# Reworked tail of the image pipeline: last-image path with its own term buffer, merged inverse transform in PSUM, and reordered final rounds on all engines

A Trainium2 kernel in raw Bass, reviewed for correctness before it was run.

## The reference

~~~python
import numpy as np
import jax
import jax.numpy as jnp
def _softmax(x, axis=-1):
    return jax.nn.softmax(x, axis=axis)
def _gelu(x):
    return jax.nn.gelu(x, approximate=True)
def _silu(x):
    return jax.nn.silu(x)
def _sigmoid(x):
    return jax.nn.sigmoid(x)
def _layernorm(x, axis=-1, eps=1e-05):
    m = jnp.mean(x, axis=axis, keepdims=True)
    v = jnp.var(x, axis=axis, keepdims=True)
    return (x - m) / jnp.sqrt(v + eps)
def _scatter_add(tgt, idx, src, axis=0):
    return tgt.at[idx].add(src)
def _segment_sum(src, seg, n):
    return jax.ops.segment_sum(src, seg, n)
kernel_name = 'mk_conv_preact_d2_conv_nchw512_r4_cc65c7'
def setup_inputs(seed: int=0):
    np.random.seed(seed)
    _w = jnp.asarray
    def _rec_inputs():
        import jax
        import jax.numpy as jnp
        _gk = jax.random.key(seed)
        x = -7.109e-05 + 0.9999 * jax.random.normal(jax.random.fold_in(_gk, 1), (32, 128, 16, 16), jnp.float32)
        return x
    x = _rec_inputs()
    def _L0_conv_setup():
        import jax, jax.numpy as jnp
        import numpy as np
        GRID_SIZE = 5
        SPLINE_ORDER = 3
        GRID_RANGE = (-6.0, 6.0)
        def make_grid(in_features):
            h = (GRID_RANGE[1] - GRID_RANGE[0]) / GRID_SIZE
            g = np.arange(-SPLINE_ORDER, GRID_SIZE + SPLINE_ORDER + 1, dtype=np.float32) * h + GRID_RANGE[0]
            return jnp.asarray(np.tile(g[None, :], (in_features, 1)))
        def b_splines(x, grid):
            xg = x[:, :, None]
            bases = ((xg >= grid[:, :-1]) & (xg < grid[:, 1:])).astype(x.dtype)
            for k in range(1, SPLINE_ORDER + 1):
                left = (xg - grid[:, :-(k + 1)]) / (grid[:, k:-1] - grid[:, :-(k + 1)]) * bases[:, :, :-1]
                right = (grid[:, k + 1:] - xg) / (grid[:, k + 1:] - grid[:, 1:-k]) * bases[:, :, 1:]
                bases = left + right
            return bases
        def kan_linear(x, grid, base_w, spline_w, scaler):
            base_out = jax.nn.silu(x) @ base_w.T
            bases = b_splines(x, grid)
            sw = spline_w * scaler[:, :, None]
            spline_out = jnp.einsum('bik,oik->bo', bases, sw)
            return base_out + spline_out
        key = jax.random.key(seed)
        ks = jax.random.split(key, 7)
        b, c, H, W = (32, 128, 16, 16)
        hidden = max(16, c // 8)
        x = jax.random.normal(ks[0], (b, c, H, W), dtype=jnp.float32)
        scale = 0.1
        return {'x': x, 'grid1': make_grid(c), 'base_w1': jax.random.normal(ks[1], (hidden, c), dtype=jnp.float32) * scale, 'spline_w1': jax.random.normal(ks[2], (hidden, c, GRID_SIZE + SPLINE_ORDER), dtype=jnp.float32) * scale, 'scaler1': jax.random.normal(ks[3], (hidden, c), dtype=jnp.float32) * scale + 1.0, 'grid2': make_grid(hidden), 'base_w2': jax.random.normal(ks[4], (c, hidden), dtype=jnp.float32) * scale, 'spline_w2': jax.random.normal(ks[5], (c, hidden, GRID_SIZE + SPLINE_ORDER), dtype=jnp.float32) * scale, 'scaler2': jax.random.normal(ks[6], (c, hidden), dtype=jnp.float32) * scale + 1.0}
    _L0_conv_all = _L0_conv_setup()
    _L0_conv_in = {k: v for k, v in _L0_conv_all.items() if k in ('grid1', 'base_w1', 'spline_w1', 'scaler1', 'grid2', 'base_w2', 'spline_w2', 'scaler2')}
    del _L0_conv_all
    def _L1_conv_setup():
        import jax, jax.numpy as jnp
        import numpy as np
        from jax import lax
        DIM = 128
        MED = 2 * DIM
        NF = 4
        SIZE = 16
        FS = SIZE // 2 + 1
        HR = int(0.5 * DIM)
        HS = int(0.5 * DIM)
        B = 16
        def _conv1x1(x, w, b):
            return jnp.einsum('bchw,oc->bohw', x, w[:, :, 0, 0]) + b[None, :, None, None]
        def _conv3x3(x, w, b):
            return lax.conv_general_dilated(x, w, (1, 1), 'SAME') + b[None, :, None, None]
        key = jax.random.key(seed)
        ks = jax.random.split(key, 12)
        n = lambda k, shape, s=0.02: jax.random.normal(k, shape, jnp.float32) * s
        return dict(x=jax.random.normal(ks[0], (B, DIM, SIZE, SIZE), jnp.float32), w_pw1=n(ks[1], (MED, DIM)), w_pw2=n(ks[2], (DIM, MED)), star_scale=jnp.ones((1,), jnp.float32), star_bias=jnp.zeros((1,), jnp.float32), rw_fc1_w=n(ks[3], (HR, DIM, 1, 1)), rw_fc1_b=jnp.zeros((HR,), jnp.float32), rw_conv_w=n(ks[4], (HR, HR, 1, 1)), rw_conv_b=jnp.zeros((HR,), jnp.float32), rw_fc2_w=n(ks[5], (NF * MED, HR, 1, 1)), rw_fc2_b=jnp.zeros((NF * MED,), jnp.float32), sp_fc1_w=n(ks[6], (HS, DIM, 3, 3)), sp_fc1_b=jnp.zeros((HS,), jnp.float32), sp_fc2_w=n(ks[7], (NF * MED, HS, 3, 3)), sp_fc2_b=jnp.zeros((NF * MED,), jnp.float32), complex_weights=n(ks[8], (SIZE, FS, NF, 2), 0.02), spatial_weights=n(ks[9], (SIZE, SIZE, NF), 0.03))
    _L1_conv_all = _L1_conv_setup()
    _L1_conv_in = {k: v for k, v in _L1_conv_all.items() if k in ('w_pw1', 'w_pw2', 'star_scale', 'star_bias', 'rw_fc1_w', 'rw_fc1_b', 'rw_conv_w', 'rw_conv_b', 'rw_fc2_w', 'rw_fc2_b', 'sp_fc1_w', 'sp_fc1_b', 'sp_fc2_w', 'sp_fc2_b', 'complex_weights', 'spatial_weights')}
    del _L1_conv_all
    return {'x': x, 'L0_conv_grid1': _L0_conv_in['grid1'], 'L0_conv_base_w1': _L0_conv_in['base_w1'], 'L0_conv_spline_w1': _L0_conv_in['spline_w1'], 'L0_conv_scaler1': _L0_conv_in['scaler1'], 'L0_conv_grid2': _L0_conv_in['grid2'], 'L0_conv_base_w2': _L0_conv_in['base_w2'], 'L0_conv_spline_w2': _L0_conv_in['spline_w2'], 'L0_conv_scaler2': _L0_conv_in['scaler2'], 'L1_conv_w_pw1': _L1_conv_in['w_pw1'], 'L1_conv_w_pw2': _L1_conv_in['w_pw2'], 'L1_conv_star_scale': _L1_conv_in['star_scale'], 'L1_conv_star_bias': _L1_conv_in['star_bias'], 'L1_conv_rw_fc1_w': _L1_conv_in['rw_fc1_w'], 'L1_conv_rw_fc1_b': _L1_conv_in['rw_fc1_b'], 'L1_conv_rw_conv_w': _L1_conv_in['rw_conv_w'], 'L1_conv_rw_conv_b': _L1_conv_in['rw_conv_b'], 'L1_conv_rw_fc2_w': _L1_conv_in['rw_fc2_w'], 'L1_conv_rw_fc2_b': _L1_conv_in['rw_fc2_b'], 'L1_conv_sp_fc1_w': _L1_conv_in['sp_fc1_w'], 'L1_conv_sp_fc1_b': _L1_conv_in['sp_fc1_b'], 'L1_conv_sp_fc2_w': _L1_conv_in['sp_fc2_w'], 'L1_conv_sp_fc2_b': _L1_conv_in['sp_fc2_b'], 'L1_conv_complex_weights': _L1_conv_in['complex_weights'], 'L1_conv_spatial_weights': _L1_conv_in['spatial_weights']}
def reference(x, L0_conv_grid1, L0_conv_base_w1, L0_conv_spline_w1, L0_conv_scaler1, L0_conv_grid2, L0_conv_base_w2, L0_conv_spline_w2, L0_conv_scaler2, L1_conv_w_pw1, L1_conv_w_pw2, L1_conv_star_scale, L1_conv_star_bias, L1_conv_rw_fc1_w, L1_conv_rw_fc1_b, L1_conv_rw_conv_w, L1_conv_rw_conv_b, L1_conv_rw_fc2_w, L1_conv_rw_fc2_b, L1_conv_sp_fc1_w, L1_conv_sp_fc1_b, L1_conv_sp_fc2_w, L1_conv_sp_fc2_b, L1_conv_complex_weights, L1_conv_spatial_weights):
    import jax
    import jax.numpy as jnp
    def _L0_conv_ref(x, grid1, base_w1, spline_w1, scaler1, grid2, base_w2, spline_w2, scaler2):
        import jax, jax.numpy as jnp
        import numpy as np
        GRID_SIZE = 5
        SPLINE_ORDER = 3
        GRID_RANGE = (-6.0, 6.0)
        def make_grid(in_features):
            h = (GRID_RANGE[1] - GRID_RANGE[0]) / GRID_SIZE
            g = np.arange(-SPLINE_ORDER, GRID_SIZE + SPLINE_ORDER + 1, dtype=np.float32) * h + GRID_RANGE[0]
            return jnp.asarray(np.tile(g[None, :], (in_features, 1)))
        def b_splines(x, grid):
            xg = x[:, :, None]
            bases = ((xg >= grid[:, :-1]) & (xg < grid[:, 1:])).astype(x.dtype)
            for k in range(1, SPLINE_ORDER + 1):
                left = (xg - grid[:, :-(k + 1)]) / (grid[:, k:-1] - grid[:, :-(k + 1)]) * bases[:, :, :-1]
                right = (grid[:, k + 1:] - xg) / (grid[:, k + 1:] - grid[:, 1:-k]) * bases[:, :, 1:]
                bases = left + right
            return bases
        def kan_linear(x, grid, base_w, spline_w, scaler):
            base_out = jax.nn.silu(x) @ base_w.T
            bases = b_splines(x, grid)
            sw = spline_w * scaler[:, :, None]
            spline_out = jnp.einsum('bik,oik->bo', bases, sw)
            return base_out + spline_out
        b, c = (x.shape[0], x.shape[1])
        s = jnp.mean(x, axis=(2, 3))
        s = jnp.nan_to_num(s)
        s = kan_linear(s, grid1, base_w1, spline_w1, scaler1)
        s = jax.nn.silu(s)
        s = kan_linear(s, grid2, base_w2, spline_w2, scaler2)
        gate = jax.nn.sigmoid(s).reshape(b, c, 1, 1)
        return x * gate
    def _L1_conv_ref(x, w_pw1, w_pw2, star_scale, star_bias, rw_fc1_w, rw_fc1_b, rw_conv_w, rw_conv_b, rw_fc2_w, rw_fc2_b, sp_fc1_w, sp_fc1_b, sp_fc2_w, sp_fc2_b, complex_weights, spatial_weights):
        import jax, jax.numpy as jnp
        import numpy as np
        from jax import lax
        DIM = 128
        MED = 2 * DIM
        NF = 4
        SIZE = 16
        FS = SIZE // 2 + 1
        HR = int(0.5 * DIM)
        HS = int(0.5 * DIM)
        B = 16
        def _conv1x1(x, w, b):
            return jnp.einsum('bchw,oc->bohw', x, w[:, :, 0, 0]) + b[None, :, None, None]
        def _conv3x3(x, w, b):
            return lax.conv_general_dilated(x, w, (1, 1), 'SAME') + b[None, :, None, None]
        Bn, _, H, W = x.shape
        r = jax.nn.relu(_conv1x1(x, rw_fc1_w, rw_fc1_b))
        r = jax.nn.relu(_conv1x1(r, rw_conv_w, rw_conv_b))
        r = _conv1x1(r, rw_fc2_w, rw_fc2_b)
        routeing = jax.nn.softmax(r.mean(axis=(2, 3)).reshape(Bn, NF, MED), axis=1)
        s = jax.nn.relu(_conv3x3(x, sp_fc1_w, sp_fc1_b))
        s = _conv3x3(s, sp_fc2_w, sp_fc2_b)
        spatial_routeing = jax.nn.softmax(s.mean(axis=(2, 3)).reshape(Bn, NF, MED), axis=1)
        xc = jnp.transpose(x, (0, 2, 3, 1))
        xp = jnp.einsum('bhwc,mc->bhwm', xc, w_pw1)
        xp = star_scale * jnp.square(jax.nn.relu(xp)) + star_bias
        xf = jnp.fft.rfft2(xp, axes=(1, 2), norm='ortho')
        cw = lax.complex(complex_weights[..., 0], complex_weights[..., 1])
        weight = jnp.einsum('bfc,hwf->bhwc', routeing.astype(cw.dtype), cw)
        spatial_weight = jnp.einsum('bfc,hwf->bhwc', spatial_routeing, spatial_weights)
        xs = jnp.fft.irfft2(xf * weight, s=(H, W), axes=(1, 2), norm='ortho')
        out = xp * spatial_weight + xs
        out = jnp.einsum('bhwm,dm->bhwd', out, w_pw2)
        return jnp.transpose(out, (0, 3, 1, 2))
    def _gn(v, G=32, eps=1e-05):
        B_, C_, H_, W_ = v.shape
        g = v.reshape(B_, G, C_ // G, H_, W_)
        m = jnp.mean(g, axis=(2, 3, 4), keepdims=True)
        s = jnp.var(g, axis=(2, 3, 4), keepdims=True)
        return ((g - m) / jnp.sqrt(s + eps)).reshape(v.shape)
    def _ln_c(v, eps=1e-06):
        m = jnp.mean(v, axis=1, keepdims=True)
        s = jnp.var(v, axis=1, keepdims=True)
        return (v - m) / jnp.sqrt(s + eps)
    def _ln_t(v, eps=1e-05):
        m = jnp.mean(v, axis=-1, keepdims=True)
        s = jnp.var(v, axis=-1, keepdims=True)
        return (v - m) / jnp.sqrt(s + eps)
    def _to_tokens(v):
        B_, C_, H_, W_ = v.shape
        return v.reshape(B_, C_, H_ * W_).transpose(0, 2, 1)
    def _from_tokens(t, like):
        B_, C_, H_, W_ = like.shape
        return t.transpose(0, 2, 1).reshape(B_, C_, H_, W_)
    x = x + _L0_conv_ref(_gn(x), L0_conv_grid1, L0_conv_base_w1, L0_conv_spline_w1, L0_conv_scaler1, L0_conv_grid2, L0_conv_base_w2, L0_conv_spline_w2, L0_conv_scaler2)
    x = x + _L1_conv_ref(_gn(x), L1_conv_w_pw1, L1_conv_w_pw2, L1_conv_star_scale, L1_conv_star_bias, L1_conv_rw_fc1_w, L1_conv_rw_fc1_b, L1_conv_rw_conv_w, L1_conv_rw_conv_b, L1_conv_rw_fc2_w, L1_conv_rw_fc2_b, L1_conv_sp_fc1_w, L1_conv_sp_fc1_b, L1_conv_sp_fc2_w, L1_conv_sp_fc2_b, L1_conv_complex_weights, L1_conv_spatial_weights)
    return x
_drawn_inputs = setup_inputs
def setup_inputs(seed=0):
    import zlib
    import numpy as np
    out = dict(_drawn_inputs(seed))
    spreads = {'L1_conv_rw_fc1_b': (0.0, 0.8),
     'L1_conv_rw_conv_b': (0.0, 0.8),
     'L1_conv_rw_fc2_b': (0.0, 0.8),
     'L1_conv_sp_fc1_b': (0.0, 0.8),
     'L1_conv_sp_fc2_b': (0.0, 0.8)}
    factors = {'L0_conv_grid1': 6.513,
     'L0_conv_base_w1': 47.687,
     'L0_conv_spline_w1': 4.834,
     'L0_conv_scaler1': 8.0,
     'L0_conv_base_w2': 3.074,
     'L0_conv_scaler2': 58.989,
     'L1_conv_w_pw1': 8.0,
     'L1_conv_w_pw2': 8.0,
     'L1_conv_rw_fc1_w': 21.804,
     'L1_conv_rw_conv_w': 8.0,
     'L1_conv_rw_fc2_w': 8.0,
     'L1_conv_sp_fc1_w': 8.0,
     'L1_conv_sp_fc2_w': 8.0,
     'L1_conv_complex_weights': 8.0,
     'L1_conv_spatial_weights': 8.0}
    for name, (base, spread) in spreads.items():
        noise = np.random.default_rng([zlib.crc32(name.encode()), seed]).standard_normal(out[name].shape)
        drawn = base * np.exp(spread * noise) if base else spread * noise
        out[name] = jnp.asarray(drawn.astype(out[name].dtype))
    for name, factor in factors.items():
        out[name] = (out[name] * factor).astype(out[name].dtype)
    return out
~~~

## The kernel before

This version passed the check below.

Parts that the change does not touch are left out, as marked.

~~~python
from contextlib import ExitStack
import numpy as np
import concourse.bass as bass
from concourse import mybir
F32 = mybir.dt.float32
F16 = mybir.dt.float16
BF16 = mybir.dt.bfloat16
I32 = mybir.dt.int32
ALU = mybir.AluOpType
ACT = mybir.ActivationFunctionType
AX = mybir.AxisListType.X
P = 128
NB = 32
C = 128
SIDE = 16
HW = SIDE * SIDE
MED = 2 * C
NF = 4
HID = 64
TAPS = 9
KH = 16
KNOTS = 12
ORDER = 3
NK = KNOTS - 1 - ORDER
GROUP = 4
EPS = 1e-5
FMAX = 3.4028235e38
IT = 4
NIT = NB // IT
PAIRS = 5
GROUPS = 6
LEFT_PART = [0, 0, 0, 1, 1, 2]
RIGHT_PART = [0, 1, 2, 0, 1, 0]
BLOCK = 32
LOOP = 7
X_CHUNKS = 8
HALF = NB // 2
NPAIR = HALF // 2
# ... lines 39 to 96 left out
EARLY = {"ident": P, "group": P, "apart": P, "grid1": KNOTS, "spline1": NK * KH, "base1": KH, "scaler1": KH}
KAN2 = {"grid2": KNOTS, "spline2": NK * C, "base2": C, "scaler2": C}
LATER = {"conv": TAPS * HID, "rw1": HID, "pw1": MED, "rwc": P, "pw2": MED, "logit_bias": 32, "hidden_bias": 3,
         "star": 2, "forward": 4 * 64, "inverse": 2 * P, "pixel_filters": 2 * NF}
SYM = {"sym": 4 * 2 * P, "filters": 2 * 2 * NF}
# ... lines 102 to 104 left out
def build(nc, x, early, kan2, later, sym, branch_r, branch_s, out):
    ctx = ExitStack()
    with ctx:
        def sb(name, shape, dt=F32):
            return ctx.enter_context(nc.sbuf_tensor(name, shape, dt))
        def ps(name, shape, dt=F32):
            return ctx.enter_context(nc.psum_tensor(name, shape, dt))
        def sem(name):
            return ctx.enter_context(nc.semaphore(name))
# ... lines 114 to 185 left out
        f_res = sb("f_res", [P, 4, NF])
        f_part = sb("f_part", [P, 3, 4, NF], BF16)
        by_image = sb("by_image", [P, 2, MED])
        logit = sb("logit", [P, 32, NPAIR])[:, :, :]
        rt_res = sb("rt_res", [P, 32, NPAIR])[:, :, :]
        rt_cols = sb("rt_cols", [P, 2, 2, P, NPAIR], BF16)
        relu_v, sq_v = (sb(name, [P, 512])[:, :] for name in ("relu_v", "sq_v"))
        route = sb("route", [P, 2, P], BF16)
        eo, swt, qt = (sb(name, [P, 2, 256])[:, :, :] for name in ("eo", "swt", "qt"))
        xp = [sb(f"xp{n}", [P, 2, 256])[:, :, :] for n in range(2)]
        spec, t_re, t_im = (sb(name, [P, 2, 2, P]) for name in ("spec", "t_re", "t_im"))
        prod = sb("prod", [P, 2, 2, 2, 64])
        y_sb = sb("y_sb", [P, 2, C])
        folded = sb("folded", [P, 2, P])
        waves = sb("waves", [P, 2, P])
        bank = [ps(f"bank{n}", [P, 512])[:, :] for n in range(8)]
        mixed_slot = bank[4].rearrange("p (m a s) -> p m a s", m=2, a=2)
        mixed_pixel = bank[3].rearrange("p (m s) -> p m s", m=2)
        in_x = [sem(f"in_x{n}") for n in range(X_CHUNKS)]
        in_early, in_kan2, in_later, in_sym, in_branch = (sem(n) for n in (
            "in_early", "in_kan2", "in_later", "in_sym", "in_branch"))
        zeroed, const_set, kan_w_ready, inv_ready = (sem(n) for n in ("zeroed", "const_set", "kan_w_ready", "inv_ready"))
        rt_zeroed = sem("rt_zeroed")
        dve_step, pool_step = sem("dve_step"), sem("pool_step")
        max_cols, max_rows, max_diag, max_done, max_ready = (sem(n) for n in (
            "max_cols", "max_rows", "max_diag", "max_done", "max_ready"))
        scaled, split_hi, split_lo = sem("scaled"), sem("split_hi"), sem("split_lo")
        filt_done, filt_copied, filt_cols, filt_ready = (sem(n) for n in ("filt_done", "filt_copied", "filt_cols", "filt_ready"))
        stats_in, dist_ready, rel_ready, gm_in, gm_out, var_ready, std_ready, kan_in, kan_sig, kan_rhs, kan_done, coef_ready = (
            [sem(f"{name}{half}") for half in range(2)] for name in (
                "stats_in", "dist_ready", "rel_ready", "gm_in", "gm_out", "var_ready", "std_ready", "kan_in", "kan_sig",
                "kan_rhs", "kan_done", "coef_ready"))
        tables_set = sem("tables_set")
        logits_read, win_done = sem("logits_read"), sem("win_done")
        zh_ready, zl_ready = [sem(f"zh_ready{n}") for n in range(NIT)], sem("zl_ready")
        rw1_done, conv_done, rwc_done = sem("rw1_done"), sem("conv_done"), sem("rwc_done")
        r1_ready, s1_ready, r2_ready = sem("r1_ready"), sem("s1_ready"), sem("r2_ready")
        sums_ready, logits_done, copied, turned, soft_in, soft_exp = (sem(n) for n in (
            "sums_ready", "logits_done", "copied", "turned", "soft_in", "soft_exp"))
        rt_ready, rt_dup, rt_done, rt_out = sem("rt_ready"), sem("rt_dup"), sem("rt_done"), sem("rt_out")
        v_done, relu_ready, sq_ready, xp_ready, eo_ready = (sem(n) for n in (
            "v_done", "relu_ready", "sq_ready", "xp_ready", "eo_ready"))
        dft_done, xt_done, w_done, spec_ready, sw_ready = (sem(n) for n in (
            "dft_done", "xt_done", "w_done", "spec_ready", "sw_ready"))
        terms_ready, prod_ready, qt_ready, y_done, y_ready = (sem(n) for n in (
            "terms_ready", "prod_ready", "qt_ready", "y_done", "y_ready"))
        sp_done, sp_added, folded_done, folded_ready, waves_ready, fin_ready, stored = (sem(n) for n in (
            "sp_done", "sp_added", "folded_done", "folded_ready", "waves_ready", "fin_ready", "stored"))
        def one(ap, n):
            if isinstance(n, int):
                return ap[:, n]
            return ap[:, bass.ds(n, 1)].squeeze(1)
        def half_of(half):
            return slice(half * HALF, (half + 1) * HALF)
        def pixels(t):
            return t.rearrange("p k (h w) -> p k h w", w=SIDE)
        def of_part(half, part, last):
            rows = rt_cols[:, half].rearrange("p m (q g f) b -> p (m q) g (f b)", q=4, f=NF)
            first = LEFT_PART.index(part)
            return rows[:, :, first, :] if last is None else rows[:, :, first + 1:last + 1, :]
        kan_bank = [bank[6], bank[7]]
        gm_var, gm_dev, gm_mean, kan_hid, kan_out = ([b[:, n * HALF:(n + 1) * HALF] for b in kan_bank] for n in (0, 1, 2, 4, 6))
        block = ctx.enter_context(nc.Block())
        @block.sync
        def _(sp):
            k = NB // X_CHUNKS
            def load(n):
                sp.dma_start(x_all[:, n * k:(n + 1) * k, :],
                             x[n * k:(n + 1) * k].rearrange("b c h w -> c b (h w)")).then_inc(in_x[n], 16)
            sp.dma_start(early_sb[:, :], early).then_inc(in_early, 16)
            for n in range(X_CHUNKS // 2):
                load(n)
            sp.dma_start(later_sb[:, :], later).then_inc(in_later, 16)
            sp.dma_start(sym_all[:, :], sym).then_inc(in_sym, 16)
            for n in range(X_CHUNKS // 2, X_CHUNKS):
                load(n)
            sp.dma_start(rwf_t[:, :, :], branch_r.rearrange("i (f m) -> i f m", f=NF)).then_inc(in_branch, 16)
            sp.dma_start(sp_t[:, :, :, :], branch_s.rearrange("i (q f m) -> i q f m", q=PAIRS, f=NF)).then_inc(in_branch, 16)
            out_v = out.rearrange("b c h w -> c b (h w)")
            with sp.Fori(0, NB) as i:
                sp.wait_ge(fin_ready, i + 1)
                sp.dma_start(one(out_v, i), one(x_all, i)).then_inc(stored, 16)
            sp.wait_ge(stored, 16 * NB)
        @block.gpsimd
        def _(pool):
            steps = Steps(pool, pool_step)
            pool.memset(f_cols[:, :, :].rearrange("p a b -> p (a b)").bitcast(F32), 0.0).then_inc(zeroed, 1)
            pool.memset(win_p[:, :, :], 0.0).then_inc(zeroed, 1)
            pool.memset(r2_p[:, :], 0.0).then_inc(zeroed, 1)
            pool.memset(t_im[:, :, :, :], 0.0).then_inc(zeroed, 1)
            pool.wait_ge(in_kan2, 16)
            pool.wait_ge(inv_ready, 2)
            pool.tensor_tensor(kan2_t[:, 0:NK, :], kan2_t[:, 0:NK, :],
                               scaler2_sb.unsqueeze(1).broadcast_to([KH, NK, C]), ALU.mult).then_inc(kan_w_ready, 1)
            unused = rt_cols[:, :, :, :, :].rearrange("p h m (q g f) b -> p (h m q) (g f b)", q=4, f=NF)[:, :, GROUPS * NF * NPAIR:]
            pool.memset(unused, 0.0).then_inc(rt_zeroed, 1)
            def places(half, layer):
                n = (C, KH)[layer]
# ... lines 284 to 286 left out
                for k in range(1, ORDER + 1):
                    m = KNOTS - k
                    pool.tensor_tensor(k_rel[0:n, k - 1, 0:m, images], k_dist[0:n, 0:m, images],
                                       k_inv[0:n, layer, k - 1, 0:m].unsqueeze(2).broadcast_to([n, m, HALF]), ALU.mult).then_inc(rel_ready[half], 1)
            places(0, 0)
            places(0, 1)
            pool.wait_ge(kan_rhs[0], 3)
            pool.wait_ge(split_hi, 1)
            pool.tensor_tensor(split_l[:, :], split_src, split_h[:, :], ALU.subtract).then_inc(split_lo, 1)
            pool.wait_ge(coef_ready[0], 1)
            pool.wait_ge(filt_copied, 1)
# ... lines 298 to 304 left out
            for g in range(GROUPS):
                for branch in range(2):
                    sides = slice(2 * branch, 2 * branch + 2)
                    cells = f_cols[:, sides, :].rearrange("p n (j s g f) -> p n j s g f", j=2, s=2, f=NF)
                    pool.tensor_copy(cells[:, :, :, 1 - branch, g, :],
                                     f_part[:, RIGHT_PART[g], sides, :].unsqueeze(2).broadcast_to([P, 2, 2, NF])).then_inc(filt_cols, 1)
            places(1, 0)
            places(1, 1)
            def products(i):
                pool.wait_ge(terms_ready, 3 * i + 3)
                if not isinstance(i, int) or i >= 1:
                    pool.wait_ge(y_done, i)
                halved = [t[:, :, :, :].rearrange("p m a (o s) -> p m a o s", o=2) for t in (t_re, t_im)]
                pool.tensor_tensor(prod[:, :, :, 0, :], halved[0][:, :, 0], halved[1][:, :, 1], ALU.subtract).then_inc(prod_ready, 1)
                pool.tensor_tensor(prod[:, :, :, 1, :], halved[0][:, :, 1], halved[1][:, :, 0], ALU.add).then_inc(prod_ready, 1)
            def unfold(i, ahead=True):
                pool.wait_ge(folded_ready, 2 * i + 2)
                if ahead:
                    pool.wait_ge(eo_ready, 2 * i + 8)
                if not isinstance(i, int) or i >= 1:
                    pool.wait_ge(fin_ready, i)
                pool.tensor_tensor(waves[:, 0, :], folded[:, 0, :], folded[:, 1, :], ALU.add).then_inc(waves_ready, 1)
                pool.tensor_tensor(waves[:, 1, :], folded[:, 0, :], folded[:, 1, :], ALU.subtract).then_inc(waves_ready, 1)
                pool.wait_ge(waves_ready, 2 * i + 2)
                pool.wait_ge(sp_added, i + 1)
                pool.tensor_tensor(one(x_all, i), one(x_all, i), waves[:, :, :].rearrange("p u s -> p (u s)"), ALU.add).then_inc(fin_ready, 1)
            products(0)
            products(1)
            unfold(0)
            with pool.Fori(1, NB // 2 - 1) as j:
                for i in (2 * j, 2 * j + 1):
                    products(i)
                    unfold(i - 1)
            for i in (NB - 2, NB - 1):
                products(i)
                unfold(i - 1, False)
        @block.scalar
        def _(act):
            act.dma_start(kan2_sb[:, :], kan2).then_inc(in_kan2, 16)
            tables = Steps(act, tables_set)
            def ahead(function):
                tables.settle()
                tables.did(act.activation(scratch[:, :], eps[:, 0:1], function))
            act.wait_ge(const_set, 1)
            ahead(ACT.Sqrt)
            def deviation(half, n):
                act.wait_ge(const_set, 1)
                act.wait_ge(var_ready[half], n)
                act.activation(small[:, 0, half_of(half)], gm_var[half], ACT.Sqrt, bias=eps[:, 0:1]).then_inc(std_ready[half], 1)
            def sigmoid_sum(half, layer):
                n, sums = ((KH, kan_hid), (C, kan_out))[layer]
# ... lines 356 to 363 left out
            act.wait_ge(filt_done, 1)
            act.activation(f_res[:, 0:2, :], bank[5][:, 0:2 * NF].rearrange("p (a f) -> p a f", a=2), ACT.Identity).then_inc(filt_copied, 1)
            sigmoid_sum(0, 0)
            sigmoid_in(0, 1)
            act.wait_ge(max_ready, 1)
            for n, span in enumerate(spans):
                act.activation(later_sb[:, span], later_sb[:, span], ACT.Identity, scale=w_inv[:, n:n + 1]).then_inc(scaled, 1)
            act.wait_ge(scaled, 3)
            act.activation(split_h[:, :], split_src, ACT.Identity).then_inc(split_hi, 1)
            sigmoid_sum(0, 1)
            ahead(ACT.Sqrt)
            deviation(0, 2)
            def z_high(it, images=range(IT)):
                for k in images:
                    b = it * IT + k
                    act.activation(z_all[:, b, 0, :], x_all[:, b, :], ACT.Identity,
                                   bias=coef[:, 3, b:b + 1], scale=coef[:, 2, b:b + 1]).then_inc(zh_ready[it], 1)
            def route_hidden(it):
                act.wait_ge(rw1_done, it + 1)
                if it >= 1:
                    act.wait_ge(rwc_done, it)
                act.activation(r1[:, :], bank[2 + it % 2], ACT.Relu, bias=bias_col[:, 1:2], scale=w_max[:, 1:2]).then_inc(r1_ready, 1)
            def conv_hidden(it):
                act.wait_ge(conv_done, it + 1)
                for j in range(2):
                    act.activation(s_all[:, it, j].rearrange("p h w -> p (h w)"), bank[it % 2][:, j * HW:(j + 1) * HW], ACT.Relu,
                                   bias=bias_col[:, 0:1], scale=w_max[:, 0:1], accum_out=win[:, 1, 1, it, j:j + 1]).then_inc(s1_ready, 1)
            def second_hidden(it):
                act.wait_ge(rwc_done, it + 1)
                if it >= 1:
                    act.wait_ge(r2_ready, 2 * it)
                for j in range(2):
                    act.activation(r2[:, j, :], bank[5 + j][:, 0:HW], ACT.Relu,
                                   bias=bias_col[:, 2:3], accum_out=r2_sum[:, it, j:j + 1]).then_inc(r2_ready, 1)
            act.wait_ge(coef_ready[0], 1)
            z_high(0, (0, 1))
# ... lines 400 to 405 left out
            act.wait_ge(filt_done, 2)
            act.activation(filters[:, :], bank[4].bitcast(BF16)[:, 0:512], ACT.Identity).then_inc(filt_ready, 1)
            second_hidden(0)
            sigmoid_in(1, 0)
# ... lines 410 to 430 left out
            def logits_copy(half):
                act.wait_ge(logits_done, half + 1)
                if half:
                    act.wait_ge(turned, 1)
                act.activation(by_image[:, 1, :], bank[4 + 2 * half][:, MED * half:MED * half + MED], ACT.Identity).then_inc(copied, 1)
                act.activation(by_image[:, 0, :], bank[7 - 7 * half][:, 0:MED], ACT.Identity).then_inc(copied, 1)
            def exponentials(half):
                act.wait_ge(soft_in, half + 1)
                act.activation(logit, logit, ACT.Exp).then_inc(soft_exp, 1)
            def repeated_part(half, part):
                act.wait_ge(rt_ready, 3 * half + part + 1)
                copies = of_part(half, part, (2, 4)[part])
                act.activation(copies, of_part(half, part, None).unsqueeze(2).broadcast_to(list(copies.shape)), ACT.Identity).then_inc(rt_dup, 1)
            def relu_square(i):
                act.wait_ge(v_done, i + 1)
                if not isinstance(i, int) or i >= 1:
                    act.wait_ge(sq_ready, i)
                act.activation(relu_v[:, :], bank[0], ACT.Relu, scale=w_max[:, 2:3]).then_inc(relu_ready, 1)
                act.wait_ge(relu_ready, i + 1)
                if not isinstance(i, int) or i >= 1:
                    act.wait_ge(xp_ready, i)
                act.activation(sq_v[:, :], relu_v[:, :], ACT.Square).then_inc(sq_ready, 1)
            def spectrum(i):
                act.wait_ge(dft_done, i + 1)
                if not isinstance(i, int) or i >= 1:
                    act.wait_ge(terms_ready, 3 * i)
                act.activation(spec[:, :, :, :].rearrange("p m a s -> p (m a s)"), bank[2], ACT.Identity).then_inc(spec_ready, 1)
            def spatial_mix(i):
                act.wait_ge(w_done, i + 1)
                if not isinstance(i, int) or i >= 1:
                    act.wait_ge(qt_ready, i)
                act.activation(swt[:, :, :], mixed_pixel, ACT.Identity).then_inc(sw_ready, 1)
            def route_copy(n):
                act.wait_ge(rt_done, n + 1)
                if not isinstance(n, int) or n >= 1:
                    act.wait_ge(w_done, 2 * n)
                act.activation(route[:, :, :], bank[7][:, 0:2 * P].rearrange("p (m c) -> p m c", m=2), ACT.Identity).then_inc(rt_out, 1)
            def y_copy(i):
                act.wait_ge(y_done, i + 1)
                if not isinstance(i, int) or i >= 1:
                    act.wait_ge(folded_done, i)
                act.activation(y_sb[:, :, :].rearrange("p a d -> p (a d)"), bank[1][:, 0:2 * C], ACT.Identity).then_inc(y_ready, 1)
            def folded_copy(i):
                act.wait_ge(folded_done, i + 1)
                if not isinstance(i, int) or i >= 1:
                    act.wait_ge(waves_ready, 2 * i)
                act.activation(folded[:, 0, :], bank[7][:, 2 * P:3 * P], ACT.Identity,
                               bias=one(coef[:, 1, :].unsqueeze(2), i)).then_inc(folded_ready, 1)
                act.activation(folded[:, 1, :], bank[7][:, 3 * P:], ACT.Identity).then_inc(folded_ready, 1)
            logits_copy(0)
            z_high(6)
# ... lines 482 to 498 left out
            spatial_mix(0)
            def round_of(i, pair, j, between=None):
                relu_square(i + 2)
                spectrum(i + 1)
# ... lines 503 to 511 left out
            round_of(2, 1, 0)
            round_of(3, 1, 1, lambda: logits_copy(1))
            round_of(4, 2, 0)
            round_of(5, 2, 1)
            exponentials(1)
            round_of(6, 3, 0)
            round_of(7, 3, 1)
            round_of(8, 4, 0)
            repeated_part(1, 0)
            round_of(9, 4, 1)
            repeated_part(1, 1)
            round_of(10, 5, 0)
            round_of(11, 5, 1)
            round_of(12, 6, 0)
            round_of(13, 6, 1)
            with act.Fori(LOOP, NB // 2 - 1) as pair:
                round_of(2 * pair, pair, 0)
                round_of(2 * pair + 1, pair, 1)
            spectrum(NB - 1)
            spatial_mix(NB - 1)
            y_copy(NB - 2)
            folded_copy(NB - 2)
            y_copy(NB - 1)
            folded_copy(NB - 1)
        @block.vector
        def _(dve):
            steps = Steps(dve, dve_step)
            tt = dve.tensor_tensor
            dve.memset(eps[:, :], EPS).then_inc(const_set, 1)
            dve.memset(ones[:, :], 1.0).then_inc(const_set, 1)
            steps.did(dve.memset(k_in[:, 0, :], 0.0))
            dve.wait_ge(in_early, 16)
            tt(kan1_t[:, 0:NK, :], kan1_t[:, 0:NK, :],
               scaler1_sb.unsqueeze(1).broadcast_to([C, NK, KH]), ALU.mult).then_inc(kan_w_ready, 1)
            dve.tensor_copy(ident_b[:, :], ident).then_inc(const_set, 1)
            def inverses(layer, n, grid):
                for k in range(1, ORDER + 1):
                    steps.did(tt(k_den[0:n, layer, k - 1, 0:KNOTS - k], grid[:, k:KNOTS], grid[:, 0:KNOTS - k], ALU.subtract))
                steps.settle()
# ... lines 551 to 558 left out
            def statistics(start, stop):
                k = NB // X_CHUNKS
                for b in range(start, stop):
                    if b % k == 0:
                        dve.wait_ge(in_x[b // k], 16)
                    dve.bn_stats(stats[:, b, :], x_all[:, b, :]).then_inc(stats_in[b // HALF], 1)
            t0, t1, t2, t3, t4, t5, _, t6 = (small[:, n, :] for n in range(1, 9))
            def channel_stats(half):
                images = half_of(half)
                m_e, m_o, v_e, v_o = (stats[:, images, n] for n in (1, 4, 2, 5))
                dve.wait_ge(stats_in[half], HALF)
                tt(t0[:, images], m_e, m_o, ALU.add).then_inc(gm_in[half], 1)
                steps.did(tt(t1[:, images], m_e, m_o, ALU.subtract))
                steps.did(tt(t2[:, images], v_e, v_o, ALU.add))
# ... lines 573 to 579 left out
            def group_spread(half, n):
# ... lines 581 to 588 left out
                steps.then(tt(t4[:, images], t6[:, images], t6[:, images], ALU.mult))
                tt(t5[:, images], t4[:, images], var[:, images], ALU.add).then_inc(gm_in[half], 1)
            def inverse_deviation(half, n):
                images = half_of(half)
# ... lines 593 to 602 left out
            def kan_layer(half, layer):
# ... lines 604 to 606 left out
                full = [n, KNOTS, HALF]
                tt(k_dist[0:n, :, images], s.broadcast_to(full), grid.unsqueeze(2).broadcast_to(full), ALU.subtract).then_inc(dist_ready[half], 1)
                dve.wait_ge(dist_ready[half], layer + 1)
                steps.then(dve.tensor_scalar(k_ge[0:n, :, images], k_dist[0:n, :, images], 0.0, None, ALU.is_ge))
                steps.then(dve.scalar_tensor_tensor(out=k_bas[0:n, :, images], in0=k_dist[0:n, 1:KNOTS, images], scalar=0.0,
                                                    in1=k_ge[0:n, 0:KNOTS - 1, images], op0=ALU.is_lt, op1=ALU.mult))
                for k in range(1, ORDER + 1):
# ... lines 614 to 620 left out
                    else:
                        tt(k_rhs[0:n, 0:NK, images], k_t[0:n, 0:NK, images], k_u[0:n, 0:NK, images], ALU.subtract).then_inc(kan_rhs[half], 1)
                dve.wait_ge(kan_sig[half], 1 + 2 * layer)
                tt(k_rhs[0:n, NK, images], k_in[0:n, 0, images], k_in[0:n, 1, images], ALU.mult).then_inc(kan_rhs[half], 1)
# ... lines 625 to 751 left out
            def logits(half):
                dve.wait_ge(turned, half + 1)
                found = bank[7 - 7 * half].rearrange("p (s m f n j) -> p m j s f n", s=2, m=2, f=NF, j=2)
                for m in range(2):
                    for j in range(2):
                        rows_mj = slice(16 * m + 8 * j, 16 * m + 8 * j + 8)
                        tt(logit[:, rows_mj, :].rearrange("p (s f) b -> p s f b", s=2),
                           found[:, m, j, :, :, half * NPAIR:(half + 1) * NPAIR],
                           bias_t[:, rows_mj].rearrange("p (s f) -> p s f", s=2).unsqueeze(3).broadcast_to([P, 2, NF, NPAIR]),
                           ALU.add).then_inc(logits_read, 1)
            def centred(half):
                dve.wait_ge(logits_read, 4 * half + 4)
                steps.then(dve.tensor_reduce(sm, by_filter.rearrange("p q f b -> p q b f"), AX, ALU.max))
                tt(by_filter, by_filter, sm.unsqueeze(2).broadcast_to(over), ALU.subtract).then_inc(soft_in, 1)
            def routing(half):
                dve.wait_ge(soft_exp, half + 1)
# ... lines 768 to 780 left out
            def halves(i, p):
                dve.wait_ge(sq_ready, i + 1)
                if not isinstance(i, int) or i >= 2:
                    dve.wait_ge(xt_done, i - 1)
                dve.tensor_scalar(xp[p].rearrange("p t m -> p (t m)"), sq_v, star[:, 0:1],
                                  star[:, 1:2], ALU.mult, ALU.add).then_inc(xp_ready, 1)
                dve.wait_ge(xp_ready, i + 1)
                if not isinstance(i, int) or i >= 1:
                    dve.wait_ge(dft_done, i)
                    dve.wait_ge(eo_ready, 2 * i)
                tt(eo[:, 0, :], xp[p][:, 0, :], xp[p][:, 1, :], ALU.add).then_inc(eo_ready, 1)
                tt(eo[:, 1, :], xp[p][:, 0, :], xp[p][:, 1, :], ALU.subtract).then_inc(eo_ready, 1)
            def terms(i):
                dve.wait_ge(spec_ready, i + 1)
                dve.wait_ge(w_done, i + 1)
                if not isinstance(i, int) or i >= 1:
                    dve.wait_ge(prod_ready, 2 * i)
                wide_shape = [P, 2, 2, P - 2]
                tt(t_re[:, :, :, 2:P], spec[:, :, :, 2:P], mixed_slot[:, :, 0, 2:P].unsqueeze(2).broadcast_to(wide_shape), ALU.mult).then_inc(terms_ready, 1)
                tt(t_im[:, :, :, 2:P], spec[:, :, :, 2:P], mixed_slot[:, :, 1, 2:P].unsqueeze(2).broadcast_to(wide_shape), ALU.mult).then_inc(terms_ready, 1)
                tt(t_re[:, :, :, 0:2], spec[:, :, :, 0:2], mixed_slot[:, :, :, 0:2], ALU.mult).then_inc(terms_ready, 1)
            def spatial(i):
                dve.wait_ge(sw_ready, i + 1)
                dve.wait_ge(xt_done, i + 1)
                if not isinstance(i, int) or i >= 1:
                    dve.wait_ge(sp_done, i)
                tt(qt[:, :, :], bank[5].rearrange("p (m s) -> p m s", m=2), swt[:, :, :], ALU.mult).then_inc(qt_ready, 1)
            def finish(i):
                dve.wait_ge(sp_done, i + 1)
                dve.scalar_tensor_tensor(out=one(x_all, i), in0=one(x_all, i), scalar=one(coef[:, 0, :].unsqueeze(2), i),
                                         in1=bank[6][:, 0:HW], op0=ALU.mult, op1=ALU.add).then_inc(sp_added, 1)
            image_sums(0)
            z_low(5)
# ... lines 814 to 844 left out
            round_of(6, 0)
            routing(1)
            round_of(7, 1)
            routing_part(1, 0)
            round_of(8, 0)
            routing_part(1, 1)
            round_of(9, 1)
            routing_part(1, 2)
            round_of(10, 0)
            round_of(11, 1)
            round_of(12, 0)
            round_of(13, 1)
            with dve.Fori(LOOP, NB // 2 - 1) as j:
                round_of(2 * j, 0)
                round_of(2 * j + 1, 1)
            terms(NB - 1)
            spatial(NB - 1)
            finish(NB - 2)
            finish(NB - 1)
            dve.wait_ge(folded_ready, 2 * NB)
            dve.wait_ge(fin_ready, NB - 1)
            steps.did(tt(waves[:, 0, :], folded[:, 0, :], folded[:, 1, :], ALU.add))
            steps.then(tt(waves[:, 1, :], folded[:, 0, :], folded[:, 1, :], ALU.subtract))
            dve.wait_ge(sp_added, NB)
            tt(x_all[:, NB - 1, :], x_all[:, NB - 1, :], waves[:, :, :].rearrange("p u s -> p (u s)"), ALU.add).then_inc(fin_ready, 1)
        @block.tensor
        def _(pe):
            mm = pe.matmul
            def turn(dst, src, n):
                return pe.transpose(dst, src, ident[0:n, 0:n])
            def group_means(half, n):
                pe.wait_ge(gm_in[half], 2 * n - 1)
                src = (small[:, 1, half_of(half)], mean[:, half_of(half)])[n - 1]
                for dst, w in ((gm_dev[half], apart), (gm_mean[half], group)):
                    last = mm(dst, w, src, start=True, stop=True)
                last.then_inc(gm_out[half], 1)
            def group_variances(half, n):
                pe.wait_ge(gm_in[half], 2 * n)
                mm(gm_var[half], group, small[:, 6, half_of(half)], start=True, stop=True).then_inc(var_ready[half], 1)
            def kan_sums(half, layer):
                n, w, dst, outputs = ((C, kan1_t, kan_hid[half], KH), (KH, kan2_t, kan_out[half], C))[layer]
# ... lines 886 to 910 left out
            pe.wait_ge(max_cols, 3)
            turn(bank[0][0:3, 128:256], maxima[:, :], P).then_inc(max_rows, 1)
            stir(8)
            kan_sums(0, 0)
            pe.wait_ge(max_diag, 1)
            pe.wait_ge(const_set, 3)
            mm(bank[0][:, 256:259], ones[:, :], maxima_d[:, :], start=True, stop=True).then_inc(max_done, 1)
            stir(16)
            kan_sums(0, 1)
# ... lines 920 to 1057 left out
            def mix(i, pair, j):
                pe.wait_ge(rt_out, pair + 1)
                if not isinstance(i, int) or i >= 1:
                    pe.wait_ge(terms_ready, 3 * i)
                    pe.wait_ge(sw_ready, i)
                for m in range(2):
                    for s in range(2):
                        start = BLOCK * (2 * j + s)
                        last = mm(bank[3 + s][:, m * HW:(m + 1) * HW], route[start:start + BLOCK, m, :],
                                  filters[start:start + BLOCK, (1 - s) * HW:(2 - s) * HW], start=True, stop=True)
                last.then_inc(w_done, 1)
            def turn_route(n, half):
                if isinstance(n, int) and n == 0:
# ... lines 1071 to 1074 left out
                if not isinstance(n, int) or n >= 2:
                    pe.wait_ge(folded_ready, 4 * (n - 1))
                for m in range(2):
                    last = mm(bank[7][:, m * P:(m + 1) * P], one(rt_cols[:, half, m].rearrange("p r b -> p b r"), n - half * NPAIR),
                              ident_b[:, :], start=True, stop=True)
                last.then_inc(rt_done, 1)
            def reduce(i):
                pe.wait_ge(prod_ready, 2 * i + 2)
                if not isinstance(i, int) or i >= 1:
                    pe.wait_ge(y_ready, i)
                for odd in range(2):
                    for m in range(2):
                        last = mm(bank[1][:, odd * C:(odd + 1) * C], prod[:, m, odd].rearrange("p a s -> p (a s)"), pw2_t[:, m, :],
                                  start=(m == 0), stop=(m == 1))
                last.then_inc(y_done, 1)
            def compose(i, turned_routes):
                pe.wait_ge(qt_ready, i + 1)
                if isinstance(i, int) and i == 3:
                    pe.wait_ge(copied, 3)
                if not isinstance(i, int) or i >= 1:
                    pe.wait_ge(sp_added, i)
                for m in range(2):
                    last = mm(bank[6][:, 0:HW], pw2_t[:, m, :], qt[:, m, :], start=(m == 0), stop=(m == 1))
                last.then_inc(sp_done, 1)
                pe.wait_ge(y_ready, i + 1)
                pe.wait_ge(rt_out, turned_routes)
                if not isinstance(i, int) or i >= 1:
                    pe.wait_ge(folded_ready, 2 * i)
                for odd in range(2):
                    last = mm(bank[7][:, (2 + odd) * P:(3 + odd) * P], y_sb[:, odd, :], inverse[:, odd, :], start=True, stop=True)
# ... lines 1105 to 1126 left out
            mix(0, 0, 0)
            def round_of(i, pair, j, half=0, between=None):
                if isinstance(i, int) and i == 0:
                    waves_of(1, 1)
# ... lines 1131 to 1146 left out
                    pe.wait_ge(s1_ready, 2 * NIT)
                reduce(i)
                if isinstance(i, int) and i == 0:
                    pe.wait_ge(r2_ready, 2 * NIT)
                compose(i, pair + 2)
            def logits_between():
                pe.wait_ge(relu_ready, 6)
                logits(1)
            def turn_between():
                pe.wait_ge(relu_ready, 7)
                turn_logits(1)
            for i in range(HALF - 2):
                round_of(i, i // 2, i % 2, 0, {3: logits_between, 4: turn_between}.get(i))
            pe.wait_ge(rt_ready, 6)
            pe.wait_ge(rt_dup, 4)
            with pe.Fori(0, 4) as k:
                for n in range(4):
                    round_of(4 * k + HALF - 2 + n, 2 * k + NPAIR - 1 + n // 2, n % 2, 1)
            transform(NB - 1, 1)
            mix(NB - 1, NPAIR * 2 - 1, 1)
            reduce(NB - 2)
            compose(NB - 2, NB // 2)
            reduce(NB - 1)
            compose(NB - 1, NB // 2)
def packed(pack, rows, parts):
    assert list(parts) == list(pack)
    flat = [np.reshape(parts[name], (rows, pack[name])) for name in pack]
    return np.ascontiguousarray(np.concatenate(flat, axis=1))
def layout(inputs):
    given = {name.split("_conv_", 1)[-1]: np.asarray(a) for name, a in inputs.items()}
    con = {name: a.astype(np.float32) for name, a in constants().items()}
    twice = lambda a: np.concatenate([a, a])
    rwc = np.zeros((P, P), np.float32)
    rwc[:HID, :HID] = rwc[HID:, HID:] = rwc[:HID, HID:] = rwc[HID:, :HID] = given["rw_conv_w"][:, :, 0, 0].T
    early = packed(EARLY, P, {
        "ident": con["ident"], "group": con["group"], "apart": con["apart"], "grid1": given["grid1"],
        "spline1": given["spline_w1"].transpose(1, 2, 0), "base1": given["base_w1"].T, "scaler1": given["scaler1"].T,
    })
    kan2 = packed(KAN2, KH, {
# ... lines 1186 to 1205 left out
def kernel(**inputs):
# ... lines 1207 to 1210 left out
    for name, a in layout(inputs).items():
        arrays[f"in_{name}"] = a = np.ascontiguousarray(a)
        args.append(nc.dram_tensor(f"in_{name}", a.shape, mybir.dt.from_np(a.dtype), kind="ExternalInput").ap())
    args.append(nc.dram_tensor("out_0", (NB, C, SIDE, SIDE), F32, kind="ExternalOutput").ap())
# ... lines 1215 to 1218 left out
~~~

## The change

The change shortens the drain after the last image. The final rounds are unrolled so that the last image's forward transform, filter mix and pixel transposes start earlier. The Vector engine forms that image's products itself from a separate buffer laid over `z32`. The inverse transform is widened into `inverse_all`, so spatial and spectral parts accumulate in one PSUM bank, while ScalarE pre-scales the last image. One add and one store then finish it.

~~~diff
--- before.py
+++ after.py
@@ -197,8 +197,10 @@
         prod = sb("prod", [P, 2, 2, 2, 64])
         y_sb = sb("y_sb", [P, 2, C])
         folded = sb("folded", [P, 2, P])
         waves = sb("waves", [P, 2, P])
+        inverse_all = sb("inverse_all", [P, 2, HW])
+        t_last = z32[:, :, :].rearrange("p k s -> p (k s)").rearrange("p (c m a s) -> p c m a s", c=2, m=2, a=2)
         bank = [ps(f"bank{n}", [P, 512])[:, :] for n in range(8)]
         mixed_slot = bank[4].rearrange("p (m a s) -> p m a s", m=2, a=2)
         mixed_pixel = bank[3].rearrange("p (m s) -> p m s", m=2)
         in_x = [sem(f"in_x{n}") for n in range(X_CHUNKS)]
@@ -228,8 +230,9 @@
         dft_done, xt_done, w_done, spec_ready, sw_ready = (sem(n) for n in (
             "dft_done", "xt_done", "w_done", "spec_ready", "sw_ready"))
         terms_ready, prod_ready, qt_ready, y_done, y_ready = (sem(n) for n in (
             "terms_ready", "prod_ready", "qt_ready", "y_done", "y_ready"))
+        inverse_ready, x_scaled, last_ready = sem("inverse_ready"), sem("x_scaled"), sem("last_ready")
         sp_done, sp_added, folded_done, folded_ready, waves_ready, fin_ready, stored = (sem(n) for n in (
             "sp_done", "sp_added", "folded_done", "folded_ready", "waves_ready", "fin_ready", "stored"))
         def one(ap, n):
             if isinstance(n, int):
@@ -261,11 +264,13 @@
                 load(n)
             sp.dma_start(rwf_t[:, :, :], branch_r.rearrange("i (f m) -> i f m", f=NF)).then_inc(in_branch, 16)
             sp.dma_start(sp_t[:, :, :, :], branch_s.rearrange("i (q f m) -> i q f m", q=PAIRS, f=NF)).then_inc(in_branch, 16)
             out_v = out.rearrange("b c h w -> c b (h w)")
-            with sp.Fori(0, NB) as i:
+            with sp.Fori(0, NB - 1) as i:
                 sp.wait_ge(fin_ready, i + 1)
                 sp.dma_start(one(out_v, i), one(x_all, i)).then_inc(stored, 16)
+            sp.wait_ge(last_ready, 1)
+            sp.dma_start(out_v[:, NB - 1], x_all[:, NB - 1]).then_inc(stored, 16)
             sp.wait_ge(stored, 16 * NB)
         @block.gpsimd
         def _(pool):
             steps = Steps(pool, pool_step)
@@ -316,29 +321,34 @@
                     pool.wait_ge(y_done, i)
                 halved = [t[:, :, :, :].rearrange("p m a (o s) -> p m a o s", o=2) for t in (t_re, t_im)]
                 pool.tensor_tensor(prod[:, :, :, 0, :], halved[0][:, :, 0], halved[1][:, :, 1], ALU.subtract).then_inc(prod_ready, 1)
                 pool.tensor_tensor(prod[:, :, :, 1, :], halved[0][:, :, 1], halved[1][:, :, 0], ALU.add).then_inc(prod_ready, 1)
-            def unfold(i, ahead=True):
+            def unfold(i, ahead=True, between=None):
                 pool.wait_ge(folded_ready, 2 * i + 2)
                 if ahead:
                     pool.wait_ge(eo_ready, 2 * i + 8)
                 if not isinstance(i, int) or i >= 1:
                     pool.wait_ge(fin_ready, i)
                 pool.tensor_tensor(waves[:, 0, :], folded[:, 0, :], folded[:, 1, :], ALU.add).then_inc(waves_ready, 1)
                 pool.tensor_tensor(waves[:, 1, :], folded[:, 0, :], folded[:, 1, :], ALU.subtract).then_inc(waves_ready, 1)
+                if between:
+                    between()
                 pool.wait_ge(waves_ready, 2 * i + 2)
                 pool.wait_ge(sp_added, i + 1)
                 pool.tensor_tensor(one(x_all, i), one(x_all, i), waves[:, :, :].rearrange("p u s -> p (u s)"), ALU.add).then_inc(fin_ready, 1)
             products(0)
             products(1)
             unfold(0)
-            with pool.Fori(1, NB // 2 - 1) as j:
+            with pool.Fori(1, NB // 2 - 2) as j:
                 for i in (2 * j, 2 * j + 1):
                     products(i)
                     unfold(i - 1)
-            for i in (NB - 2, NB - 1):
-                products(i)
-                unfold(i - 1, False)
+            products(NB - 4)
+            unfold(NB - 5)
+            products(NB - 3)
+            unfold(NB - 4, True, lambda: products(NB - 2))
+            unfold(NB - 3, False)
+            unfold(NB - 2, False)
         @block.scalar
         def _(act):
             act.dma_start(kan2_sb[:, :], kan2).then_inc(in_kan2, 16)
             tables = Steps(act, tables_set)
@@ -523,17 +533,27 @@
             round_of(10, 5, 0)
             round_of(11, 5, 1)
             round_of(12, 6, 0)
             round_of(13, 6, 1)
-            with act.Fori(LOOP, NB // 2 - 1) as pair:
+            with act.Fori(LOOP, NB // 2 - 2) as pair:
                 round_of(2 * pair, pair, 0)
                 round_of(2 * pair + 1, pair, 1)
+            round_of(NB - 4, NB // 2 - 2, 0)
+            relu_square(NB - 1)
+            spectrum(NB - 2)
+            spatial_mix(NB - 2)
+            y_copy(NB - 3)
             spectrum(NB - 1)
+            folded_copy(NB - 3)
             spatial_mix(NB - 1)
+            act.activation(inverse_all[:, :, 0:P], inverse[:, :, :], ACT.Identity).then_inc(inverse_ready, 1)
+            act.activation(inverse_all[:, 0, P:], inverse[:, 0, :], ACT.Identity).then_inc(inverse_ready, 1)
+            act.activation(inverse_all[:, 1, P:], inverse[:, 1, :], ACT.Identity, scale=-1.0).then_inc(inverse_ready, 1)
             y_copy(NB - 2)
             folded_copy(NB - 2)
+            act.activation(x_all[:, NB - 1, :], x_all[:, NB - 1, :], ACT.Identity,
+                           bias=coef[:, 1, NB - 1:NB], scale=coef[:, 0, NB - 1:NB]).then_inc(x_scaled, 1)
             y_copy(NB - 1)
-            folded_copy(NB - 1)
         @block.vector
         def _(dve):
             steps = Steps(dve, dve_step)
             tt = dve.tensor_tensor
@@ -856,18 +876,33 @@
             round_of(13, 1)
             with dve.Fori(LOOP, NB // 2 - 1) as j:
                 round_of(2 * j, 0)
                 round_of(2 * j + 1, 1)
-            terms(NB - 1)
-            spatial(NB - 1)
+            def terms_last():
+                i = NB - 1
+                dve.wait_ge(spec_ready, i + 1)
+                dve.wait_ge(w_done, i + 1)
+                re_last, im_last = t_last[:, 0], t_last[:, 1]
+                wide_shape = [P, 2, 2, P - 2]
+                tt(re_last[:, :, :, 2:P], spec[:, :, :, 2:P], mixed_slot[:, :, 0, 2:P].unsqueeze(2).broadcast_to(wide_shape), ALU.mult).then_inc(terms_ready, 1)
+                tt(im_last[:, :, :, 2:P], spec[:, :, :, 2:P], mixed_slot[:, :, 1, 2:P].unsqueeze(2).broadcast_to(wide_shape), ALU.mult).then_inc(terms_ready, 1)
+                tt(re_last[:, :, :, 0:2], spec[:, :, :, 0:2], mixed_slot[:, :, :, 0:2], ALU.mult).then_inc(terms_ready, 1)
+            steps.did(dve.memset(t_last[:, 1, :, :, 0:2], 0.0))
+            terms_last()
+            steps.settle()
+            dve.wait_ge(terms_ready, 3 * NB)
+            dve.wait_ge(y_done, NB - 1)
+            dve.wait_ge(prod_ready, 2 * NB - 2)
+            halved = [t_last[:, n].rearrange("p m a (o s) -> p m a o s", o=2) for n in range(2)]
+            tt(prod[:, :, :, 0, :], halved[0][:, :, 0], halved[1][:, :, 1], ALU.subtract).then_inc(prod_ready, 1)
+            tt(prod[:, :, :, 1, :], halved[0][:, :, 1], halved[1][:, :, 0], ALU.add).then_inc(prod_ready, 1)
             finish(NB - 2)
-            finish(NB - 1)
-            dve.wait_ge(folded_ready, 2 * NB)
-            dve.wait_ge(fin_ready, NB - 1)
-            steps.did(tt(waves[:, 0, :], folded[:, 0, :], folded[:, 1, :], ALU.add))
-            steps.then(tt(waves[:, 1, :], folded[:, 0, :], folded[:, 1, :], ALU.subtract))
-            dve.wait_ge(sp_added, NB)
-            tt(x_all[:, NB - 1, :], x_all[:, NB - 1, :], waves[:, :, :].rearrange("p u s -> p (u s)"), ALU.add).then_inc(fin_ready, 1)
+            dve.wait_ge(sw_ready, NB)
+            dve.wait_ge(xt_done, NB)
+            tt(qt[:, :, :], bank[0].rearrange("p (m s) -> p m s", m=2), swt[:, :, :], ALU.mult).then_inc(qt_ready, 1)
+            dve.wait_ge(sp_done, NB)
+            dve.wait_ge(x_scaled, 1)
+            tt(x_all[:, NB - 1, :], x_all[:, NB - 1, :], bank[6][:, 0:HW], ALU.add).then_inc(last_ready, 1)
         @block.tensor
         def _(pe):
             mm = pe.matmul
             def turn(dst, src, n):
@@ -1158,17 +1193,37 @@
             for i in range(HALF - 2):
                 round_of(i, i // 2, i % 2, 0, {3: logits_between, 4: turn_between}.get(i))
             pe.wait_ge(rt_ready, 6)
             pe.wait_ge(rt_dup, 4)
-            with pe.Fori(0, 4) as k:
+            with pe.Fori(0, 3) as k:
                 for n in range(4):
                     round_of(4 * k + HALF - 2 + n, 2 * k + NPAIR - 1 + n // 2, n % 2, 1)
-            transform(NB - 1, 1)
+            for i in range(NB - 6, NB - 3):
+                round_of(i, i // 2, i % 2, 1)
+            expand(NB - 1)
+            transform(NB - 2, 0)
+            mix(NB - 2, NPAIR * 2 - 1, 0)
+            reduce(NB - 3)
+            waves_of(NB - 1, 1)
+            compose(NB - 3, NB // 2)
             mix(NB - 1, NPAIR * 2 - 1, 1)
+            pe.wait_ge(relu_ready, NB)
+            for m in range(2):
+                for t in range(2):
+                    last = turn(bank[0][:, m * HW + t * P:m * HW + (t + 1) * P], xp[1][:, t, m * P:(m + 1) * P], P)
+            last.then_inc(xt_done, 1)
             reduce(NB - 2)
             compose(NB - 2, NB // 2)
             reduce(NB - 1)
-            compose(NB - 1, NB // 2)
+            pe.wait_ge(qt_ready, NB)
+            pe.wait_ge(sp_added, NB - 1)
+            for m in range(2):
+                mm(bank[6][:, 0:HW], pw2_t[:, m, :], qt[:, m, :], start=(m == 0), stop=False)
+            pe.wait_ge(y_ready, NB)
+            pe.wait_ge(inverse_ready, 3)
+            for odd in range(2):
+                last = mm(bank[6][:, 0:HW], y_sb[:, odd, :], inverse_all[:, odd, :], start=False, stop=(odd == 1))
+            last.then_inc(sp_done, 1)
 def packed(pack, rows, parts):
     assert list(parts) == list(pack)
     flat = [np.reshape(parts[name], (rows, pack[name])) for name in pack]
     return np.ascontiguousarray(np.concatenate(flat, axis=1))
~~~

## The check

The check is the build for the chip, then a run in the instruction-level simulator with its race detector on. The run must end, and the outputs must be finite and agree with the reference within bounds. The ways it can end:

A. it passes
B. a data race: two accesses to the same memory (SBUF, PSUM or DRAM) that nothing orders, a PSUM bank conflict among them
C. a semaphore race: a wait that different increments can meet, or an increment or clear that is not ordered with a wait and can change what the wait sees
D. deadlock or hang: instructions wait on each other for ever, whether the build finds the cycle, the simulator stops, or the run times out
E. NaN or inf turns up in an output or on the way
F. wrong values: finite, but they differ from the reference by more than the check allows
G. a read of memory that was never written or still holds another tile's data, or an access out of bounds
H. the build refuses the kernel: no space, an operand or instruction that the hardware rules do not allow, or a check of the builder such as low-precision accumulation
I. the chip stops the program with an error

## The review, before the run

**Trip counts.** PE now runs rounds 0..13, then `pe.Fori(0, 3)` for 14..25, then 26, 27, 28. Round 29 is written out by hand.
- ScalarE loops to round 27, calls `round_of(NB - 4, ...)`, then spells out round 29.
- Pool loops `j` over 1..13 (products 2..27, unfolds 1..26). The tail adds products 28, 29, 30 and unfolds 27..30.
- VectorE still runs to 29. Images 0 to 30 are handled once on every engine.

**Semaphore totals.**
- `prod_ready`: Pool gives 62. VectorE adds two only after `dve.wait_ge(prod_ready, 2 * NB - 2)`, so a wait for 62 cannot be met by the wrong engine.
- `fin_ready` ends at 31, and the store loop asks for at most 31. Image 31 uses `last_ready`. `stored` reaches 512.
- `folded_ready` ends at 62, and unfold 30 asks for 62. `waves_ready` is asked for 60 by `folded_copy(30)`.
- `sp_added` ends at 31, the most that PE and Pool ask for. `sp_done` and `xt_done` reach 32.
- `unfold(28)` waits `eo_ready` 64, the full total. Later unfolds pass False.

**Deadlock.**
- PE `waves_of(31)` needs `halves(31)`, which needs the transform of image 30, already issued. `compose(29)` follows and needs `y_copy(29)`, which ScalarE issues before `spectrum(31)`.
- `mix(31)` needs terms 93 and `sw_ready` 31, both from round 29.
- `reduce(30)` needs `products(30)`, placed between the waves and the final add of `unfold(28)`. Its own waits ask only for terms 93 and `y_done` 30.
- VectorE's last product waits for `reduce(30)`, which does not depend on it. `finish(30)` needs only the first half of `compose(30)`.
- The least visible point is the order inside VectorE round 29. `waves_of(31)` now precedes `compose(29)`, so `halves(31)` must come before `spatial(30)` and `finish(29)`. The body is hidden. ScalarE issues `relu_square(i + 2)` first, and Pool's `eo_ready` hint suggests `halves` leads there too.

**Buffers.**
- `t_last` over `z32`: splitting into `c m a s` needs 1024 floats for `s` = 128, which four images of 256 pixels give. The old `z_low` use ends many rounds earlier and is ordered through PE. Slots 0:2 of the imaginary part are zeroed, and `steps.settle()` plus `terms_ready` 96 precede the reads. The Trainium skill's VectorE page names such a wait as one cure for a stale read after a write on one engine.
- `prod`: the overwrite waits for `y_done` 31 and `prod_ready` 62.
- `bank[0]`: the transposes wait for `relu_ready` 32. `xp[1]` is complete because `eo_ready` 64 follows `xp_ready` 32. VectorE waits for `xt_done` 32.
- `qt`: `finish(30)` has waited for `sp_done` 31, so `compose(30)` has read it.
- `spec`, `bank[4]` and `bank[3]`: guarded by terms 93, `w_done` 32 and `sw_ready` 31.
- `y_sb`: `y_copy(31)` waits for `folded_done` 31.
- `x_all[:, 31]`: ScalarE rescales it after terms 93, long after its other readers. VectorE waits for `x_scaled`. `coef` row 0 is presumably complete at `coef_ready`, since row 2 should be derived from it.

**PSUM group.** PE waits for `sp_added` 31 before reusing `bank[6]`. Only the first of four matmuls has start=True, and nothing else writes that bank between them. By the Trainium skill's PSUM page, the others then accumulate. The read waits for `sp_done` 32.

**Algebra.** The old result was x·c0 + spatial + c1 + (f0 ± f1). The new `inverse_all` holds [inv0, inv0] and [inv1, −inv1], giving the same sum, with c0 and c1 applied by ScalarE. All of it is fp32, and the (u, s) order matches `waves`. The `(m s)` layout of `bank[0]` matches `swt`.

**Build.** `inverse_all` adds 2 KiB per partition and there are three more semaphores. Total SBUF use is not visible; a rough sum of the visible tensors leaves room. Each VectorE instruction has at most one PSUM tensor input.

Least trust: the hidden VectorE order behind the early `waves_of(NB - 1, 1)`.

A 85%, B 4%, C 1%, D 4%, E 0.5%, F 2%, G 1%, H 2%, I 0.5%

Forecast: A

## The result

The version passed the check. It also gave the right result on a Trainium2 chip.

## Which parts matter

Each of these was run through the same check:

- the change without its part at lines 527 to 869 (from `with act.Fori(LOOP, NB // 2 - 1) as pair:`) of the kernel before: deadlocked ("DeadlockException: Deadlock detected! / simulate(): machine quiescent with 6 timeline(s) still parked — deadlock: /   core 0 I-1717: parked on SemWait { wait: SyncWait { sync_type: semaphore, id: 202, ant_name: Some("sp_done"), wait_mode: sem_ge_imm, wait_value: Some(32), wait_reg: None }, receive_overhead_ns: 7 }")
- the change without its part at lines 1162 to 1170 (from `with pe.Fori(0, 4) as k:`) of the kernel before: gave wrong values ("output 0 (32, 128, 16, 16): relative error 1.731e-01 (under 2e-2 is asked for); farthest at (31, 45, 9, 8): 7.204686164855957 for -10.673240661621094")

## Why

The version holds because each resource used for the last image has its own ordering, and because the counters split between engines still add up.

**Products for image 31.** Pool's `products` calls cover images 0 to 30, which gives `prod_ready` 62. VectorE adds the last two itself, after `dve.wait_ge(prod_ready, 2 * NB - 2)` and `dve.wait_ge(y_done, NB - 1)`. So `prod` is overwritten only after `reduce(30)` has read it, and the value 64 cannot be reached early.

The terms go to `t_last`, so `terms_last` can write while Pool may still read `t_re` and `t_im` for image 30. The same code aimed at `t_re`, with no wait on `prod_ready`, would leave those two accesses unordered (not run).

**The run without lines 527 to 869.** This puts back the old ScalarE and VectorE tails. VectorE's old order is `terms(NB - 1)`, `spatial(NB - 1)`, `finish(NB - 2)`, `finish(NB - 1)`, and the last of these waits for `sp_done` 32, the wait in the message.

PE's new order is `compose(NB - 2, NB // 2)`, then `reduce(NB - 1)`, then the final matmuls that give the 32nd `sp_done`. `reduce(NB - 1)` asks for `prod_ready` 64, and only 62 are given. So PE stands there, and VectorE waits for PE. Had PE passed, `pe.wait_ge(inverse_ready, 3)` would also have had no producer. PE's position is derived from the code; the message prints only one parked wait.

That wait also shows VectorE finishing its loop, round 29 included, under PE's new order with `waves_of(NB - 1, 1)` ahead of `compose(NB - 3, NB // 2)`.

**Transposes in `bank[0]`.** PE waits `pe.wait_ge(relu_ready, NB)`, so ScalarE has read the expanded values. VectorE reads the bank after `dve.wait_ge(xt_done, NB)`.

**Accumulation in `bank[6]`.** `pe.wait_ge(sp_added, NB - 1)` lets VectorE finish reading image 30. Only the first of the four matmuls starts a group. The Trainium skill's PSUM page says that a first matmul clears the written-bits of its bank in the quadrants it writes, and that later unflagged ones add where the bits have been set since. A second start on the `y_sb` matmuls would have overwritten the spatial part (not run).

`inverse_all` carries the sum and the difference through `scale=-1.0`, which replaces the two `waves` operations.

**The run without lines 1162 to 1170.** This puts back the old PE tail, and every visible wait can still be met. `compose(NB - 1, NB // 2)` gives `sp_done` 32 but leaves the spectral part in `bank[7]`, where nothing reads it. VectorE multiplies by `bank[0]`, while the unchanged `spatial` shows the transposes belonging in `bank[5]`. The run ended with relative error 1.731e-01, farthest at image 31, which fits.

**Last store.** Pool's `fin_ready` ends at 31, the store loop asks for at most 31, and image 31 goes through `last_ready`. Keeping the loop at `NB` would have asked for a 32nd `fin_ready` that no engine gives (not run).

**Not settled.** Both runs restore one side of a joint change, so they show that the sides need each other. They do not show which single wait is indispensable. The earlier life of `z32` and the body of `waves_of` are in lines left out; for those, the passing run is the evidence.

## On a chip

A simulator pass alone leaves open whether the four-matmul group in `bank[6]` and the bank sharing between engines behave the same on silicon. The result stated above answers this for the run made there, since the version also gave the right result on a Trainium2 chip. Whether the tail became shorter rests on nothing shown.

## The review in hindsight

The forecast was right. The deciding step was counting each split semaphore to its end: "VectorE adds two only after `dve.wait_ge(prod_ready, 2 * NB - 2)`, so a wait for 62 cannot be met by the wrong engine." The deadlocked run turns on that same count, because without VectorE's two increments PE cannot pass `reduce(NB - 1)`. The algebra paragraph covers what the run with wrong values lost.

The place named as least trusted, VectorE's order in round 29, lay in lines left out, and the passing run settles it.

One detail is right and can be made more exact. The review says `halves(31)` "needs the transform of image 30, already issued". The line `dve.wait_ge(xt_done, i - 1)` gives 30, which is image 29's transpose if each image counts once, as `spatial` implies. Image 30 enters through `dve.wait_ge(dft_done, i)`, which asks for 31. Both are issued earlier, as the review says.

## What to carry to other kernels

When a loop's last trip is peeled and its work moved to other engines, recount every semaphore to its final value on both the giving and the asking side; here a missing pair of `prod_ready` increments leaves PE, and then VectorE, waiting for ever. Also check that each consumer reads the bank its producer now writes, because counters can all be satisfied while data goes elsewhere, as the run with the old PE tail showed. When two results are merged into one PSUM group, check that only the first matmul starts it.
